# Embedding-row front end run one slot further ahead, with row scaling moved from VectorE to ScalarE

A Trainium2 kernel in raw Bass, reviewed for correctness before it was run.

## The reference

~~~python
import numpy as np
import jax
import jax.numpy as jnp
def _softmax(x, axis=-1):
    return jax.nn.softmax(x, axis=axis)
def _gelu(x):
    return jax.nn.gelu(x, approximate=True)
def _silu(x):
    return jax.nn.silu(x)
def _sigmoid(x):
    return jax.nn.sigmoid(x)
def _layernorm(x, axis=-1, eps=1e-05):
    m = jnp.mean(x, axis=axis, keepdims=True)
    v = jnp.var(x, axis=axis, keepdims=True)
    return (x - m) / jnp.sqrt(v + eps)
def _scatter_add(tgt, idx, src, axis=0):
    return tgt.at[idx].add(src)
def _segment_sum(src, seg, n):
    return jax.ops.segment_sum(src, seg, n)
kernel_name = 'mk_dlrm_tower_d1_rec_r8_89283b'
def setup_inputs(seed: int=0):
    np.random.seed(seed)
    _w = jnp.asarray
    def _rec_inputs():
        import jax
        import jax.numpy as jnp
        _tk = jax.random.key(seed)
        ids = jnp.stack([jax.random.randint(jax.random.fold_in(_tk, 200 + f), (2048,), 0, v, jnp.int32) for f, v in enumerate([12500, 12500, 1000, 1250, 12500, 125000, 1000, 1250, 12500, 1000, 12500, 12500, 1250, 125000, 125000, 12500, 12500, 1000, 1000, 1000, 1250, 1000, 1250, 1250, 1000, 1000])], axis=1)
        tbl_0 = 0.05 * jax.random.normal(jax.random.fold_in(_tk, 500 + 0), (12500, 64), jnp.float32)
        tbl_1 = 0.05 * jax.random.normal(jax.random.fold_in(_tk, 500 + 1), (12500, 64), jnp.float32)
        tbl_2 = 0.05 * jax.random.normal(jax.random.fold_in(_tk, 500 + 2), (1000, 64), jnp.float32)
        tbl_3 = 0.05 * jax.random.normal(jax.random.fold_in(_tk, 500 + 3), (1250, 64), jnp.float32)
        tbl_4 = 0.05 * jax.random.normal(jax.random.fold_in(_tk, 500 + 4), (12500, 64), jnp.float32)
        tbl_5 = 0.05 * jax.random.normal(jax.random.fold_in(_tk, 500 + 5), (125000, 64), jnp.float32)
        tbl_6 = 0.05 * jax.random.normal(jax.random.fold_in(_tk, 500 + 6), (1000, 64), jnp.float32)
        tbl_7 = 0.05 * jax.random.normal(jax.random.fold_in(_tk, 500 + 7), (1250, 64), jnp.float32)
        tbl_8 = 0.05 * jax.random.normal(jax.random.fold_in(_tk, 500 + 8), (12500, 64), jnp.float32)
        tbl_9 = 0.05 * jax.random.normal(jax.random.fold_in(_tk, 500 + 9), (1000, 64), jnp.float32)
        tbl_10 = 0.05 * jax.random.normal(jax.random.fold_in(_tk, 500 + 10), (12500, 64), jnp.float32)
        tbl_11 = 0.05 * jax.random.normal(jax.random.fold_in(_tk, 500 + 11), (12500, 64), jnp.float32)
        tbl_12 = 0.05 * jax.random.normal(jax.random.fold_in(_tk, 500 + 12), (1250, 64), jnp.float32)
        tbl_13 = 0.05 * jax.random.normal(jax.random.fold_in(_tk, 500 + 13), (125000, 64), jnp.float32)
        tbl_14 = 0.05 * jax.random.normal(jax.random.fold_in(_tk, 500 + 14), (125000, 64), jnp.float32)
        tbl_15 = 0.05 * jax.random.normal(jax.random.fold_in(_tk, 500 + 15), (12500, 64), jnp.float32)
        tbl_16 = 0.05 * jax.random.normal(jax.random.fold_in(_tk, 500 + 16), (12500, 64), jnp.float32)
        tbl_17 = 0.05 * jax.random.normal(jax.random.fold_in(_tk, 500 + 17), (1000, 64), jnp.float32)
        tbl_18 = 0.05 * jax.random.normal(jax.random.fold_in(_tk, 500 + 18), (1000, 64), jnp.float32)
        tbl_19 = 0.05 * jax.random.normal(jax.random.fold_in(_tk, 500 + 19), (1000, 64), jnp.float32)
        tbl_20 = 0.05 * jax.random.normal(jax.random.fold_in(_tk, 500 + 20), (1250, 64), jnp.float32)
        tbl_21 = 0.05 * jax.random.normal(jax.random.fold_in(_tk, 500 + 21), (1000, 64), jnp.float32)
        tbl_22 = 0.05 * jax.random.normal(jax.random.fold_in(_tk, 500 + 22), (1250, 64), jnp.float32)
        tbl_23 = 0.05 * jax.random.normal(jax.random.fold_in(_tk, 500 + 23), (1250, 64), jnp.float32)
        tbl_24 = 0.05 * jax.random.normal(jax.random.fold_in(_tk, 500 + 24), (1000, 64), jnp.float32)
        tbl_25 = 0.05 * jax.random.normal(jax.random.fold_in(_tk, 500 + 25), (1000, 64), jnp.float32)
        _rk = jax.random.fold_in(_tk, 7)
        r_dense_t = 7.22013e-05 + 1.00017 * jax.random.normal(jax.random.fold_in(_rk, 101), (2048, 256), jnp.float32)
        W_top1 = 0.0360844 * jax.random.normal(jax.random.fold_in(_tk, 801), (768, 512), jnp.float32)
        W_top2 = 0.0441942 * jax.random.normal(jax.random.fold_in(_tk, 802), (512, 256), jnp.float32)
        W_top3 = 0.0625 * jax.random.normal(jax.random.fold_in(_tk, 803), (256, 1), jnp.float32)
        b_top1 = jnp.zeros((512,), jnp.float32)
        b_top2 = jnp.zeros((256,), jnp.float32)
        return (r_dense_t, ids, tbl_0, tbl_1, tbl_2, tbl_3, tbl_4, tbl_5, tbl_6, tbl_7, tbl_8, tbl_9, tbl_10, tbl_11, tbl_12, tbl_13, tbl_14, tbl_15, tbl_16, tbl_17, tbl_18, tbl_19, tbl_20, tbl_21, tbl_22, tbl_23, tbl_24, tbl_25, W_top1, b_top1, W_top2, b_top2, W_top3)
    r_dense_t, ids, tbl_0, tbl_1, tbl_2, tbl_3, tbl_4, tbl_5, tbl_6, tbl_7, tbl_8, tbl_9, tbl_10, tbl_11, tbl_12, tbl_13, tbl_14, tbl_15, tbl_16, tbl_17, tbl_18, tbl_19, tbl_20, tbl_21, tbl_22, tbl_23, tbl_24, tbl_25, W_top1, b_top1, W_top2, b_top2, W_top3 = _rec_inputs()
    def _L0_rec_setup():
        import jax, jax.numpy as jnp
        import numpy as np
        EPS = 1e-05
        NI = 33
        TRIL_I, TRIL_J = np.tril_indices(NI, k=-1)
        def layer_norm(x, g, b):
            m = jnp.mean(x, axis=-1, keepdims=True)
            v = jnp.mean(jnp.square(x - m), axis=-1, keepdims=True)
            return (x - m) * jax.lax.rsqrt(v + EPS) * g + b
        key = jax.random.key(seed)
        ks = jax.random.split(key, 8)
        B, D_DENSE, N_SP, D_SP = (4096, 256, 26, 64)
        E, PROJ, MAXD, NFLAT = (128, 32, 512, 528)
        dense_t = jax.random.normal(ks[0], (B, D_DENSE), dtype=jnp.float32)
        sparse_t = jax.random.normal(ks[1], (B, N_SP, D_SP), dtype=jnp.float32)
        Wd = jax.random.normal(ks[2], (E, D_DENSE), dtype=jnp.float32) / np.sqrt(D_DENSE)
        Ws = jax.random.normal(ks[3], (E, D_SP), dtype=jnp.float32) / np.sqrt(D_SP)
        Wsi = jax.random.normal(ks[4], (PROJ, N_SP), dtype=jnp.float32) / np.sqrt(N_SP)
        Wl = jax.random.normal(ks[5], (MAXD, NFLAT), dtype=jnp.float32) / np.sqrt(NFLAT)
        gd = jnp.ones((E,), jnp.float32)
        bd = jnp.zeros((E,), jnp.float32)
        gs = jnp.ones((E,), jnp.float32)
        bs = jnp.zeros((E,), jnp.float32)
        gsi = jnp.ones((PROJ,), jnp.float32)
        bsi = jnp.zeros((PROJ,), jnp.float32)
        gl = jnp.ones((MAXD,), jnp.float32)
        bl = jnp.zeros((MAXD,), jnp.float32)
        return {'dense_t': dense_t, 'sparse_t': sparse_t, 'Wd': Wd, 'gd': gd, 'bd': bd, 'Ws': Ws, 'gs': gs, 'bs': bs, 'Wsi': Wsi, 'gsi': gsi, 'bsi': bsi, 'Wl': Wl, 'gl': gl, 'bl': bl, 'dims_in_use': 384}
    _L0_rec_all = _L0_rec_setup()
    _L0_rec_in = {k: v for k, v in _L0_rec_all.items() if k in ('Wd', 'gd', 'bd', 'Ws', 'gs', 'bs', 'Wsi', 'gsi', 'bsi', 'Wl', 'gl', 'bl')}
    del _L0_rec_all
    return {'r_dense_t': r_dense_t, 'ids': ids, 'tbl_0': tbl_0, 'tbl_1': tbl_1, 'tbl_2': tbl_2, 'tbl_3': tbl_3, 'tbl_4': tbl_4, 'tbl_5': tbl_5, 'tbl_6': tbl_6, 'tbl_7': tbl_7, 'tbl_8': tbl_8, 'tbl_9': tbl_9, 'tbl_10': tbl_10, 'tbl_11': tbl_11, 'tbl_12': tbl_12, 'tbl_13': tbl_13, 'tbl_14': tbl_14, 'tbl_15': tbl_15, 'tbl_16': tbl_16, 'tbl_17': tbl_17, 'tbl_18': tbl_18, 'tbl_19': tbl_19, 'tbl_20': tbl_20, 'tbl_21': tbl_21, 'tbl_22': tbl_22, 'tbl_23': tbl_23, 'tbl_24': tbl_24, 'tbl_25': tbl_25, 'W_top1': W_top1, 'b_top1': b_top1, 'W_top2': W_top2, 'b_top2': b_top2, 'W_top3': W_top3, 'L0_rec_Wd': _L0_rec_in['Wd'], 'L0_rec_gd': _L0_rec_in['gd'], 'L0_rec_bd': _L0_rec_in['bd'], 'L0_rec_Ws': _L0_rec_in['Ws'], 'L0_rec_gs': _L0_rec_in['gs'], 'L0_rec_bs': _L0_rec_in['bs'], 'L0_rec_Wsi': _L0_rec_in['Wsi'], 'L0_rec_gsi': _L0_rec_in['gsi'], 'L0_rec_bsi': _L0_rec_in['bsi'], 'L0_rec_Wl': _L0_rec_in['Wl'], 'L0_rec_gl': _L0_rec_in['gl'], 'L0_rec_bl': _L0_rec_in['bl']}
def reference(r_dense_t, ids, tbl_0, tbl_1, tbl_2, tbl_3, tbl_4, tbl_5, tbl_6, tbl_7, tbl_8, tbl_9, tbl_10, tbl_11, tbl_12, tbl_13, tbl_14, tbl_15, tbl_16, tbl_17, tbl_18, tbl_19, tbl_20, tbl_21, tbl_22, tbl_23, tbl_24, tbl_25, W_top1, b_top1, W_top2, b_top2, W_top3, L0_rec_Wd, L0_rec_gd, L0_rec_bd, L0_rec_Ws, L0_rec_gs, L0_rec_bs, L0_rec_Wsi, L0_rec_gsi, L0_rec_bsi, L0_rec_Wl, L0_rec_gl, L0_rec_bl):
    import jax
    import jax.numpy as jnp
    def _L0_rec_ref(dense_t, sparse_t, Wd, gd, bd, Ws, gs, bs, Wsi, gsi, bsi, Wl, gl, bl, dims_in_use):
        import jax, jax.numpy as jnp
        import numpy as np
        EPS = 1e-05
        NI = 33
        TRIL_I, TRIL_J = np.tril_indices(NI, k=-1)
        def layer_norm(x, g, b):
            m = jnp.mean(x, axis=-1, keepdims=True)
            v = jnp.mean(jnp.square(x - m), axis=-1, keepdims=True)
            return (x - m) * jax.lax.rsqrt(v + EPS) * g + b
        x = layer_norm(dense_t @ Wd.T, gd, bd)
        y = layer_norm(jnp.einsum('bnd,ed->bne', sparse_t, Ws), gs, bs)
        y = jnp.einsum('bne,pn->bep', y, Wsi)
        y = layer_norm(y, gsi, bsi)
        y = jnp.swapaxes(y, 1, 2)
        T = jnp.concatenate([x[:, None, :], y], axis=1)
        Z = jnp.einsum('bnd,bmd->bnm', T, T)
        Zflat = Z[:, TRIL_I, TRIL_J]
        out = layer_norm(Zflat @ Wl.T, gl, bl)
        maxd = out.shape[-1]
        mask = (jnp.arange(maxd) < dims_in_use).astype(out.dtype)
        return out * mask
    e = jnp.stack([tbl_0[ids[:, 0]], tbl_1[ids[:, 1]], tbl_2[ids[:, 2]], tbl_3[ids[:, 3]], tbl_4[ids[:, 4]], tbl_5[ids[:, 5]], tbl_6[ids[:, 6]], tbl_7[ids[:, 7]], tbl_8[ids[:, 8]], tbl_9[ids[:, 9]], tbl_10[ids[:, 10]], tbl_11[ids[:, 11]], tbl_12[ids[:, 12]], tbl_13[ids[:, 13]], tbl_14[ids[:, 14]], tbl_15[ids[:, 15]], tbl_16[ids[:, 16]], tbl_17[ids[:, 17]], tbl_18[ids[:, 18]], tbl_19[ids[:, 19]], tbl_20[ids[:, 20]], tbl_21[ids[:, 21]], tbl_22[ids[:, 22]], tbl_23[ids[:, 23]], tbl_24[ids[:, 24]], tbl_25[ids[:, 25]]], axis=1)
    z = _L0_rec_ref(r_dense_t, e, L0_rec_Wd, L0_rec_gd, L0_rec_bd, L0_rec_Ws, L0_rec_gs, L0_rec_bs, L0_rec_Wsi, L0_rec_gsi, L0_rec_bsi, L0_rec_Wl, L0_rec_gl, L0_rec_bl, 384)
    z = z.reshape(z.shape[0], -1)
    h = jnp.concatenate([z, r_dense_t], axis=1)
    h = jnp.maximum(h @ W_top1 + b_top1, 0.0)
    h = jnp.maximum(h @ W_top2 + b_top2, 0.0)
    y = h @ W_top3
    return y
_drawn_inputs = setup_inputs
def setup_inputs(seed=0):
    import zlib
    import numpy as np
    out = dict(_drawn_inputs(seed))
    spreads = {'b_top1': (0.0, 0.1),
     'b_top2': (0.0, 0.1),
     'L0_rec_gd': (1.0, 0.6),
     'L0_rec_bd': (0.0, 0.8),
     'L0_rec_gs': (1.0, 0.6),
     'L0_rec_bs': (0.0, 0.1),
     'L0_rec_gsi': (1.0, 0.2),
     'L0_rec_bsi': (0.0, 0.1),
     'L0_rec_gl': (1.0, 0.2),
     'L0_rec_bl': (0.0, 0.1)}
    factors = {}
    for name, (base, spread) in spreads.items():
        noise = np.random.default_rng([zlib.crc32(name.encode()), seed]).standard_normal(out[name].shape)
        drawn = base * np.exp(spread * noise) if base else spread * noise
        out[name] = jnp.asarray(drawn.astype(out[name].dtype))
    for name, factor in factors.items():
        out[name] = (out[name] * factor).astype(out[name].dtype)
    return out
~~~

## The kernel before

This version passed the check below.

Parts that the change does not touch are left out, as marked.

~~~python
from contextlib import ExitStack
import concourse.bass as bass
from concourse import mybir
BATCH = 2048
N_SPARSE = 26
D_SPARSE = 64
D_DENSE = 256
E_DIM = 128
PROJ = 32
N_FLAT = 528
MAXD = 512
DIMS_IN_USE = 384
H1, H2 = 512, 256
EPS = 1e-05
P = 128
BLK = 128
BLOCKS = BATCH // BLK
TILES = BLK * N_SPARSE // P
CHUNK = 64
CHUNK_TILES = CHUNK * N_SPARSE // P
UNIT = 32
UNITS = BLK // UNIT
BANK_B = 512 // PROJ
SPAN = -(-(P + N_SPARSE - 1) // N_SPARSE)
GROUPS = [(0, 8), (8, 14), (14, 20), (20, 26)]
ITEMS = PROJ + 2
GSLOTS = UNIT // 4
STEPS = 5
LAST = STEPS - 1
STRIPS = [(1, 0, 4, 0, 0), (5, 4, 4, 0, 31), (9, 8, 4, 0, 58), (13, 12, 4, 0, 81), (17, 16, 4, 0, 100),
          (21, 20, 4, 0, 115)]
STRIPS += [(25, 24 + n, 1, LAST, 65 + 7 * n) for n in range(4)] + [(29, 28 + n, 1, LAST, 97 + 3 * n) for n in range(4)]
ROW_SUM, ROW_ONE = 64, 96
BODY = 2 * BLK
PASSES = BATCH // BODY
SLOTS = BODY // UNIT
O_CH = MAXD // P
Z_CH = DIMS_IN_USE // P
D_CH = D_DENSE // P
X_CHUNK = 512
X_CHUNKS = BATCH // X_CHUNK
H2_CH = H2 // P
PACK_DMAS = len(STRIPS) + 2
# ... lines 44 to 47 left out
def build_program(nc, table, ids, dense, size_c, base_c, eye, mask13, sel_p, sel_q,
# ... lines 49 to 53 left out
    ALU = mybir.AluOpType
    ACT = mybir.ActivationFunctionType
    AX = mybir.AxisListType.X
    with ExitStack() as ctx:
        def sb(name, shape, dt=fp32):
            return ctx.enter_context(nc.sbuf_tensor(name, shape, dt))
        def ps(name, shape):
            return ctx.enter_context(nc.psum_tensor(name, shape, fp32))
        def sem(name):
            return ctx.enter_context(nc.semaphore(name))
# ... lines 64 to 339 left out
        def _(pe):
            def transposes(q, k_par, v):
# ... lines 342 to 344 left out
                for m in range(n):
                    src = rows[k_par][:, lo + 2 * m:lo + 2 * m + 2, :].rearrange("p a d -> p (a d)")
                    ins = nc.tensor.transpose(front_ps[:, m * P:(m + 1) * P], src, eye_sb[:])
                ins.then_inc(turned, 1)
            def gram_mm(q, v):
                lo, hi = GROUPS[v]
                pe.wait_ge(turned_sb, q + 1)
                for m in range((hi - lo) // 2):
                    ins = nc.tensor.matmul(front_ps[:, m * P:(m + 1) * P], rows_t[:, m * P:(m + 1) * P], gram[:],
                                           start=True, stop=True)
                ins.then_inc(gram_done, 1)
            def u_mm(u, v):
                pe.wait_ge(rows_low, u + 1)
                wait(pe, u_low, u)
                ch, w = v // 2, v % 2
                for x in range(UNIT // BANK_B):
                    b0 = w * UNIT + x * BANK_B
                    fresh = True
                    for t in range(CHUNK_TILES):
# ... lines 364 to 367 left out
                        for part in (pat_h, pat_l):
# ... lines 369 to 372 left out
                            fresh = False
                ins.then_inc(u_done, 1)
            def y_mm(u, par):
                pe.wait_ge(u_low, u + 1)
                wait(pe, items_done, u)
                for x in range(UNIT // BANK_B):
                    cut = slice(x * BANK_B, (x + 1) * BANK_B)
# ... lines 380 to 383 left out
                    ins = nc.tensor.matmul(y_ps[:, x, :], ws_b[:], low, start=False, stop=True)
                ins.then_inc(y_done, 1)
            def z_mm(u, par):
                pe.wait_ge(items_done, u + 1)
                pe.wait_ge(x_put, u + 1)
                wait(pe, pairs_done, u)
                for g in range(GSLOTS):
                    for j in range(4):
                        t = items[par][:, j * GSLOTS + g, :]
                        ins = nc.tensor.matmul(z_ps[32 * j:32 * j + 32, g * ITEMS:(g + 1) * ITEMS],
                                               t[:, 1:1 + PROJ], t, start=True, stop=True)
                ins.then_inc(z_done, 1)
            def o_mm(i, piece):
                if piece == 0:
                    pe.wait_ge(packed_low, 3 * i + 3)
                    wait(pe, yo_copied, i)
                todo = [(c, st) for c in range(O_CH) for st in range(STEPS)]
                size = -(-len(todo) // 5)
                for c, st in todo[piece * size:(piece + 1) * size]:
# ... lines 403 to 407 left out
                    if st == LAST:
                        ins.then_inc(o_done, 1)
            def ov_mm(i):
                pe.wait_ge(o_squared, O_CH * (i + 1))
                for c in range(O_CH):
                    ins = nc.tensor.matmul(head_ps[:, place(Z_CH), :], ones_sb[:], o_sq[:, c, :],
                                           start=(c == 0), stop=(c == O_CH - 1))
                ins.then_inc(ov_done, 1)
            def h1_mm(i, par, c):
                if c == 0:
# ... lines 418 to 421 left out
                for m in range(Z_CH + D_CH):
                    x = z_sb[:, place(m), :] if m < Z_CH else dense_sb[par][:, m - Z_CH, :]
                    ins = nc.tensor.matmul(head_ps[:, place(c), :], w1_sb[:, m, c * P:(c + 1) * P], x,
                                           start=(m == 0), stop=(m == Z_CH + D_CH - 1))
                ins.then_inc(h1_done, 1)
            def h2_mm(i, c):
                if c == 0:
                    pe.wait_ge(h1_relu, 4 * (i + 1))
                for m in range(4):
                    ins = nc.tensor.matmul(head_ps[:, place(c), :], w2_sb[:, m, c * P:(c + 1) * P], h1_sb[:, m, :],
                                           start=(m == 0), stop=(m == 3))
                ins.then_inc(h2_done, 1)
            def yo_mm(i):
                pe.wait_ge(h2_relu, i + 1)
                for m in range(H2_CH):
                    ins = nc.tensor.matmul(head_ps[0:1, 2, :], w3_sb[:, m:m + 1], h2_sb[:, m, :],
                                           start=(m == 0), stop=(m == H2_CH - 1))
                ins.then_inc(yo_done, 1)
            x_proj = head_ps[:, 0:2, :].rearrange("p a n -> p (a n)")
            x_back = head_ps[:, 2:4, :].rearrange("p a n -> p (a n)")
            def x_mm(c):
                pe.wait_ge(dense_in[c], 16)
                wait(pe, xs_done, c)
                if c == X_CHUNKS - 1:
                    pe.wait_ge(wl_prep, 10)
                for b in range(X_CHUNK // P):
                    for m in range(D_CH):
                        ins = nc.tensor.matmul(x_proj[:, b * P:(b + 1) * P], x_dense[:, m, b * P:(b + 1) * P],
                                               wd_sb[:, m, :], start=(m == 0), stop=(m == D_CH - 1))
                ins.then_inc(x_pe, 1)
            def x_turn(c):
                pe.wait_ge(x_nrm, c + 1)
                for b in range(X_CHUNK // P):
                    ins = nc.tensor.transpose(x_back[:, b * P:(b + 1) * P], x_rows[:, b * P:(b + 1) * P], eye_sb[:])
                ins.then_inc(x_turned, 1)
            def x_sum_mm(c):
                pe.wait_ge(x_done, c + 1)
# ... lines 459 to 469 left out
            def prepare_slot(t):
# ... lines 471 to 478 left out
                if t == 6:
                    pe.wait_ge(wl_prep, 5)
                    pe.wait_ge(xs_done, 3)
                    for st in range(STEPS):
                        ins = nc.tensor.matmul(coef, sel_b[:, st, :], wl_sb[:, st, :],
                                               start=(st == 0), stop=(st == LAST))
                    ins.then_inc(wl_pe, 1)
                    nc.tensor.matmul(x_coef, bc_sb[0:32, :], wl_sb[0:32, LAST, :],
                                     start=True, stop=True).then_inc(wl_pe, 1)
                elif t == 7:
                    pe.wait_ge(wl_prep, 6)
                    nc.tensor.matmul(const, bc_sb[32:64, :], cs_sb[32:64, 0:MAXD],
                                     start=True, stop=True).then_inc(wl_pe, 1)
                elif t == 11:
                    pe.wait_ge(w_in[4], 4 * 16)
                    pe.wait_ge(xs_done, X_CHUNKS)
                    for c in range(4):
                        for m in range(Z_CH):
                            ins = nc.tensor.matmul(head_ps[:, 0, c:c + 1], w1_sb[:, m, c * P:(c + 1) * P],
                                                   bl_sb[:, m:m + 1], start=(m == 0), stop=(m == Z_CH - 1))
                    ins.then_inc(wl_pe, 1)
            def body(i, par):
                for s in range(SLOTS):
                    u = 8 * i + s
                    ahead = not (at_end(i) and s >= 5)
                    y_mm(u, s % 2)
                    if not (at_end(i) and s == SLOTS - 1):
                        u_mm(u + 1, (s + 1) % 4)
                    if ahead:
                        v, h = (s + 3) % 4, (s + 3) // 4
                        pe.wait_ge(gathered[h % 2][v], (i + 1 + h // 2) * 16 * (GROUPS[v][1] - GROUPS[v][0]))
                        transposes(u + 3, h % 2, v)
                    head_slots(i, head_early(par), s)
                    if prepares(i):
                        prepare_slot(u)
                    if ahead:
                        gram_mm(u + 3, v)
                    head_slots(i, head_late(par), s)
                    z_mm(u, s % 2)
            pe.wait_ge(w_in[1], 4 * 16)
            pe.wait_ge(zeroed, 8)
            pe.wait_ge(prep, 2)
            nc.tensor.transpose(y_ps[:, 0, 0:P], ws2[:], eye_sb[:]).then_inc(prep_pe, 1)
            pe.wait_ge(prep, 3)
            nc.tensor.matmul(y_ps[:, 1, 0:P], ws_e[:], ws_e[:], start=True, stop=True).then_inc(prep_pe, 1)
            pe.wait_ge(prep, 7)
            nc.tensor.matmul(u_ps[64:128, 0, 0:PROJ], ones_sb[0:N_SPARSE, 0:64],
                             wsi_sb[0:N_SPARSE, 0, :], start=True, stop=True).then_inc(prep_pe, 1)
            pe.wait_ge(prep, 8)
            x_mm(0)
            x_turn(0)
            x_sum_mm(0)
            for v in range(3):
                pe.wait_ge(gathered[0][v], 16 * (GROUPS[v][1] - GROUPS[v][0]))
                transposes(v, 0, v)
                gram_mm(v, v)
            pe.wait_ge(prep_act, 4)
            pe.wait_ge(prep, 19)
            u_mm(0, 0)
            passes(pe, body)
            for i, par in ((PASSES, 0), (PASSES + 1, 1)):
                for s in range(SLOTS):
                    head_slots(i, head_early(par), s)
                    head_slots(i, head_late(par), s)
        @block.scalar
        def _(act):
            def turn_copy(q, v):
                n = (GROUPS[v][1] - GROUPS[v][0]) // 2 * P
                act.wait_ge(turned, q + 1)
                wait(act, gram_done, q)
                nc.scalar.activation(rows_t[:, 0:n], front_ps[:, 0:n], ACT.Copy).then_inc(turned_sb, 1)
            def row_std_f(q, v):
                n = GROUPS[v][1] - GROUPS[v][0]
                act.wait_ge(gram_sum, q + 1)
                wait(act, row_invd, q)
                nc.scalar.activation(row_std[:, 0:n], row_var[:, 0:n], ACT.Sqrt, bias=eps_sb[:],
                                     scale=1.0 / E_DIM).then_inc(row_stdd, 1)
            def rows_high_f(q, v):
                lo, hi = GROUPS[v]
                act.wait_ge(rows_scaled, q + 1)
                wait(act, u_done, q - (2 if v < 3 else 3))
                nc.scalar.activation(rows_s[:, lo:hi, 0, :], rows_f[:, 0:hi - lo, :],
                                     ACT.Copy).then_inc(rows_high, 1)
            def u_high_f(u, par):
                act.wait_ge(u_done, u + 1)
                wait(act, y_done, u - 1)
                nc.scalar.activation(u_h[par][:].rearrange("p b q -> p (b q)"),
                                     u_ps[:].rearrange("p a n -> p (a n)"), ACT.Copy).then_inc(u_high, 1)
            def put_x(u, par, i, h, v):
                wait(act, z_done, u - 1)
                src = x_t[:, bass.ds(i * BODY, BODY)].rearrange("p (j h v g) -> p h v j g", j=4, h=2, v=4)[:, h, v]
                nc.scalar.activation(items[par][:, :, 0].rearrange("p (j g) -> p j g", j=4), src,
                                     ACT.Copy).then_inc(x_put, 1)
            def y_square(u):
                act.wait_ge(y_done, u + 1)
                wait(act, y_summed, u)
                nc.scalar.activation(y_sq[:].rearrange("p b q -> p (b q)"),
                                     y_ps[:].rearrange("p a n -> p (a n)"), ACT.Square).then_inc(y_squared, 1)
            def y_std_f(u):
                act.wait_ge(y_summed, u + 1)
                wait(act, y_invd, u)
                nc.scalar.activation(y_std[:], y_sum[:], ACT.Sqrt, bias=eps_sb[:],
                                     scale=1.0 / PROJ).then_inc(y_stdd, 1)
            def z_copy(u, par, s):
                act.wait_ge(z_done, u + 1)
                nc.scalar.activation(
                    pairs[par][:, :, s * GSLOTS:(s + 1) * GSLOTS].rearrange("p q g -> p g q"),
                    z_ps[:, 0:GSLOTS * ITEMS].rearrange("p (g q) -> p g q", q=ITEMS),
                    ACT.Copy).then_inc(pairs_done, 1)
            def sum_put_f(i):
                nc.scalar.activation(packed[ROW_SUM:ROW_SUM + 1, LAST, :],
                                     x_sum[:, bass.ds(i * BODY, BODY)], ACT.Copy).then_inc(sum_put, 1)
            def packed_high_f(i, part):
                if part == 0:
                    act.wait_ge(repacked, (i + 1) * PACK_DMAS * 16)
                    act.wait_ge(sum_put, i + 1)
                steps = slice(STEPS * part // 3, STEPS * (part + 1) // 3)
                nc.scalar.activation(packed_h[:, steps, :], packed[:, steps, :], ACT.Copy).then_inc(packed_high, 1)
            def o_square(i, c):
                act.wait_ge(o_done, O_CH * i + c + 1)
                nc.scalar.activation(o_sq[:, c, :], head_ps[:, place(c), :], ACT.Square).then_inc(o_squared, 1)
            def o_std_f(i):
                act.wait_ge(ov_done, i + 1)
                nc.scalar.activation(o_std, head_ps[:, place(Z_CH), :], ACT.Sqrt, bias=eps_sb[:],
                                     scale=1.0 / MAXD).then_inc(o_stdd, 1)
            def h1_act(i, c):
                act.wait_ge(h1_done, 4 * i + c + 1)
                nc.scalar.activation(h1_sb[:, c, :], head_ps[:, place(c), :], ACT.Relu, bias=b1f[:, c:c + 1]).then_inc(h1_relu, 1)
            def h2_act(i):
                act.wait_ge(h2_done, H2_CH * (i + 1))
                for c in range(H2_CH):
                    ins = nc.scalar.activation(h2_sb[:, c, :], head_ps[:, place(c), :], ACT.Relu, bias=b2_sb[:, c:c + 1])
                ins.then_inc(h2_relu, 1)
            def yo_copy(i):
                act.wait_ge(yo_done, i + 1)
                nc.scalar.activation(y_out[:, bass.ds(i * BODY, BODY)], head_ps[0:1, 2, :],
                                     ACT.Copy).then_inc(yo_copied, 1)
            head_early = {0: [(2, lambda j: o_square(j, 3))], 1: [(1, sum_put_f)], 3: [(2, lambda j: h1_act(j, 1))],
                          4: [(2, lambda j: h1_act(j, 3)), (1, lambda j: packed_high_f(j, 1))], 5: [(2, h2_act)],
                          7: [(1, lambda j: o_square(j, 1))]}
            head_late = {0: [(2, o_std_f)], 2: [(2, lambda j: h1_act(j, 0))],
                         3: [(2, lambda j: h1_act(j, 2)), (1, lambda j: packed_high_f(j, 0))],
                         4: [(1, lambda j: packed_high_f(j, 2))], 5: [(2, yo_copy)], 6: [(1, lambda j: o_square(j, 0))],
                         7: [(1, lambda j: o_square(j, 2))]}
            def prepare_slot(t):
                if t in x_slots:
                    x_square(x_slots[t])
                elif t - 1 in x_slots:
                    x_copy(x_slots[t - 1])
                elif t - 2 in x_slots:
                    x_sum_copy(x_slots[t - 2])
                if t in (8, 9):
                    act.wait_ge(wl_prep, 10)
                    nc.scalar.activation(wl_h[:, halves[t - 8], :], wl_sb[:, halves[t - 8], :],
                                         ACT.Copy).then_inc(wl_act, 1)
            def body(i, par):
                for s in range(SLOTS):
                    u = 8 * i + s
                    split = not (at_end(i) and s >= 6)
                    head_slots(i, head_early, s)
                    if prepares(i) and u - 1 in x_slots:
                        x_std_f(x_slots[u - 1])
                    if not (at_start(i) and s == 0):
                        z_copy(u - 1, par if s else 1 - par, (s - 1) % 8)
                    put_x(u, s % 2, i, s // 4, s % 4)
                    if split:
                        row_std_f(u + 2, (s + 2) % 4)
                    y_square(u)
                    if split:
                        rows_high_f(u + 2, (s + 2) % 4)
                    if not (at_end(i) and s == SLOTS - 1):
                        u_high_f(u + 1, 1 - s % 2)
                    y_std_f(u)
                    if not (at_end(i) and s >= 5):
                        turn_copy(u + 3, (s + 3) % 4)
                    head_slots(i, head_late, s)
                    if prepares(i):
                        prepare_slot(u)
            x_proj = head_ps[:, 0:2, :].rearrange("p a n -> p (a n)")
            x_back = head_ps[:, 2:4, :].rearrange("p a n -> p (a n)")
            def x_square(c):
                act.wait_ge(x_pe, c + 1)
                wait(act, x_summed, c)
                nc.scalar.activation(x_sq, x_proj, ACT.Square).then_inc(x_sqd, 1)
            def x_std_f(c):
                act.wait_ge(x_summed, c + 1)
                wait(act, x_invd, c)
                nc.scalar.activation(x_std[:], x_var[:], ACT.Sqrt, bias=eps_sb[:],
                                     scale=1.0 / E_DIM).then_inc(x_stdd, 1)
            def x_copy(c):
                act.wait_ge(x_turned, c + 1)
                nc.scalar.activation(x_t[:, c * X_CHUNK:(c + 1) * X_CHUNK], x_back, ACT.Identity, bias=bd_sb[:],
                                     scale=gd_sb[:]).then_inc(x_done, 1)
            def x_sum_copy(c):
                act.wait_ge(xs_pe, c + 1)
                nc.scalar.activation(x_sum[:, c * X_CHUNK:(c + 1) * X_CHUNK], x_proj[64:65, :],
                                     ACT.Copy).then_inc(xs_done, 1)
            act.wait_ge(zeroed, 8)
            act.wait_ge(w_in[2], 6 * 16)
            nc.scalar.activation(bs_h[:], bs_sb[:], ACT.Copy).then_inc(prep_act, 1)
            act.wait_ge(prep, 6)
            nc.scalar.activation(ws_h[:], ws_g[:], ACT.Copy).then_inc(prep_act, 1)
            act.wait_ge(prep_pe, 3)
            nc.scalar.activation(wss_h[64:128, :], u_ps[64:128, 0, 0:PROJ], ACT.Copy).then_inc(prep_act, 1)
            act.wait_ge(prep, 9)
            nc.scalar.activation(pat_h[:], pat[:], ACT.Copy).then_inc(prep_act, 1)
            x_square(0)
            x_std_f(0)
            x_copy(0)
            x_sum_copy(0)
            for v in range(3):
                turn_copy(v, v)
                if v < 2:
                    row_std_f(v, v)
                    rows_high_f(v, v)
            act.wait_ge(prep, 19)
            u_high_f(0, 0)
            act.wait_ge(w_in[5], 3 * 16)
            passes(act, body)
            z_copy(UNITS * BLOCKS - 1, 1, 7)
            for i in (PASSES, PASSES + 1):
                for s in range(SLOTS):
                    head_slots(i, head_early, s)
                    head_slots(i, head_late, s)
        @block.vector
        def _(dve):
            V = nc.vector
            def gram_reduce(q, k_par, v):
                lo, hi = GROUPS[v]
                n = hi - lo
                pr = prod[:, 0:n * D_SPARSE].rearrange("p (t d) -> p t d", d=D_SPARSE)
                dve.wait_ge(gram_done, q + 1)
                V.tensor_tensor(pr, front_ps[:, 0:n * D_SPARSE].rearrange("p (t d) -> p t d", d=D_SPARSE),
                                rows[k_par][:, lo:hi, :], ALU.mult).then_inc(gram_prod, 1)
                dve.wait_ge(gram_prod, q + 1)
                V.tensor_reduce(out=row_var[:, 0:n], in_=pr, axis=AX, op=ALU.add).then_inc(gram_sum, 1)
            def scale_rows(q, k_par, v):
                lo, hi = GROUPS[v]
                n = hi - lo
                dve.wait_ge(row_stdd, q + 1)
                V.reciprocal(row_inv[:, 0:n], row_std[:, 0:n]).then_inc(row_invd, 1)
                dve.wait_ge(row_invd, q + 1)
                wait(dve, rows_low, q)
                V.tensor_tensor(rows_f[:, 0:n, :], rows[k_par][:, lo:hi, :],
                                row_inv[:, 0:n].unsqueeze(2).to_broadcast([P, n, D_SPARSE]),
                                ALU.mult).then_inc(rows_scaled, 1)
            def rows_low_f(q, v):
                lo, hi = GROUPS[v]
                dve.wait_ge(rows_high, q + 1)
                V.tensor_tensor(rows_s[:, lo:hi, 1, :], rows_f[:, 0:hi - lo, :],
                                rows_s[:, lo:hi, 0, :].bitcast(fp32), ALU.subtract).then_inc(rows_low, 1)
            def u_low_f(u, par):
                dve.wait_ge(u_high, u + 1)
                wait(dve, y_done, u - 1)
                V.tensor_tensor(u_l[par][0:64].rearrange("p b q -> p (b q)"),
                                u_ps[0:64].rearrange("p a n -> p (a n)"),
                                u_h[par][0:64].rearrange("p b q -> p (b q)").bitcast(fp32),
                                ALU.subtract).then_inc(u_low, 1)
            def y_reduce(u):
                dve.wait_ge(y_squared, u + 1)
                wait(dve, y_stdd, u)
                V.tensor_reduce(out=y_sum[:], in_=y_sq[:], axis=AX, op=ALU.add).then_inc(y_summed, 1)
            def normalise(u, par):
                dve.wait_ge(y_stdd, u + 1)
                V.reciprocal(y_inv[:], y_std[:]).then_inc(y_invd, 1)
                dve.wait_ge(y_invd, u + 1)
                wait(dve, z_done, u - 1)
                V.tensor_tensor(items[par][:, :, 1:1 + PROJ], y_ps[:].rearrange("p a (b q) -> p (a b) q", q=PROJ),
                                y_inv[:].unsqueeze(2).to_broadcast([P, UNIT, PROJ]), ALU.mult).then_inc(items_done, 1)
            def packed_low_f(i, part):
                dve.wait_ge(packed_high, 3 * i + part + 1)
# ... lines 750 to 756 left out
            def z_norm(i):
                dve.wait_ge(o_invd, 2 * (i + 1))
                V.tensor_tensor(z_sb[:], head_ps[:, 0:Z_CH, :], o_inv.unsqueeze(1).to_broadcast([P, Z_CH, BODY]),
                                ALU.mult).then_inc(zn_done, 1)
            x_proj = head_ps[:, 0:2, :].rearrange("p a n -> p (a n)")
            def x_reduce(c):
                dve.wait_ge(x_sqd, c + 1)
                wait(dve, x_stdd, c)
                V.tensor_reduce(out=x_var[:], in_=x_sq.rearrange("p (b e) -> p b e", e=E_DIM), axis=AX,
                                op=ALU.add).then_inc(x_summed, 1)
                dve.wait_ge(x_summed, c + 1)
            def x_norm(c):
                dve.wait_ge(x_stdd, c + 1)
                V.reciprocal(x_inv[:], x_std[:]).then_inc(x_invd, 1)
                dve.wait_ge(x_invd, c + 1)
                wait(dve, x_turned, c)
                V.tensor_tensor(x_rows.rearrange("p (b e) -> p b e", e=E_DIM),
                                x_proj.rearrange("p (b e) -> p b e", e=E_DIM),
                                x_inv[:].unsqueeze(2).to_broadcast([P, X_CHUNK // P, E_DIM]),
                                ALU.mult).then_inc(x_nrm, 1)
            head_early = {1: [(2, lambda j: o_inv_f(j, 1))], 4: [(1, lambda j: packed_low_f(j, 0))]}
            head_late = {0: [(2, lambda j: o_inv_f(j, 0))], 1: [(2, z_norm)],
                         4: [(1, lambda j: packed_low_f(j, 1)), (1, lambda j: packed_low_f(j, 2))]}
            def prepare_slot(t):
# ... lines 781 to 784 left out
                if t in (0, 1):
# ... lines 786 to 788 left out
                    if t == 1:
                        dve.wait_ge(wl_sum, 2)
                        V.tensor_scalar(wl_mean[:], wl_mean[:], 1.0 / MAXD, None, ALU.mult).then_inc(wl_sum, 1)
                        V.tensor_tensor(fac[:], ga_sb[:], gb_sb[:], ALU.mult).then_inc(wl_sum, 1)
                elif t in (2, 3):
                    dve.wait_ge(wl_sum, 4)
# ... lines 795 to 797 left out
                elif t == 4:
                    sel = [P, STEPS, PROJ]
                    V.tensor_tensor(sel_a, selp_sb, bq_sb[:].unsqueeze(2).to_broadcast(sel),
                                    ALU.mult).then_inc(wl_prep, 1)
                    V.tensor_tensor(sel_b, selq_sb, bp_sb[:].unsqueeze(2).to_broadcast(sel),
                                    ALU.mult).then_inc(wl_prep, 1)
                    dve.wait_ge(wl_prep, 4)
                    V.tensor_tensor(sel_b, sel_b, sel_a, ALU.add).then_inc(wl_prep, 1)
# ... lines 806 to 808 left out
                if t in (6, 7):
                    half = wl_sb[:, halves[t - 6], :]
                    V.tensor_tensor(half, half, fac[:, halves[t - 6]].unsqueeze(2).to_broadcast(
                        [P, half.shape[1], MAXD]), ALU.mult).then_inc(wl_prep, 1)
                if t == 7:
                    dve.wait_ge(wl_pe, 3)
                    dve.wait_ge(wl_prep, 8)
                    V.tensor_scalar(wl_sb[32:64, LAST, :], cs_sb[32:64, 0:MAXD], ga_sb[32:64, LAST:STEPS], None, ALU.mult)
                    V.tensor_copy(wl_sb[ROW_SUM:ROW_SUM + 1, LAST, :], x_coef).then_inc(wl_prep, 1)
                    V.tensor_scalar(wl_sb[ROW_ONE:ROW_ONE + 1, LAST, :], const, float(E_DIM) / 2.0, None,
                                    ALU.mult).then_inc(wl_prep, 1)
                elif t in (9, 10):
                    half = halves[t - 9]
                    dve.wait_ge(wl_act, t - 8)
                    V.tensor_tensor(wl_l[:, half, :], wl_sb[:, half, :], wl_h[:, half, :].bitcast(fp32),
                                    ALU.subtract).then_inc(wl_prep, 1)
                elif t == 11:
                    dve.wait_ge(wl_pe, 4)
                    V.tensor_tensor(b1f[:], head_ps[:, 0, 0:4], b1_sb[:], ALU.add).then_inc(wl_prep, 1)
                    V.tensor_tensor(w1_sb[:, 0:Z_CH, :], w1_sb[:, 0:Z_CH, :],
                                    gl_sb[:].unsqueeze(2).to_broadcast([P, Z_CH, H1]), ALU.mult).then_inc(wl_prep, 1)
            def body(i, par):
                for s in range(SLOTS):
                    u = 8 * i + s
                    split = not (at_end(i) and s >= 6)
                    h, v = (s + 2) // 4 % 2, (s + 2) % 4
                    if split:
                        gram_reduce(u + 2, h, v)
                        scale_rows(u + 2, h, v)
                    head_slots(i, head_early, s)
                    if prepares(i) and u - 1 in x_slots:
                        x_norm(x_slots[u - 1])
                    y_reduce(u)
                    if split:
                        rows_low_f(u + 2, v)
                    normalise(u, s % 2)
                    if not (at_end(i) and s == SLOTS - 1):
                        u_low_f(u + 1, 1 - s % 2)
                    head_slots(i, head_late, s)
                    if prepares(i):
                        prepare_slot(u)
            V.memset(eps_sb[:], EPS).then_inc(zeroed, 1)
            V.memset(ones_sb[:], 1.0).then_inc(zeroed, 1)
            V.memset(gram[:], 0.0).then_inc(zeroed, 1)
            V.memset(packed[64:128, LAST, :], 0.0).then_inc(zeroed, 1)
            V.memset(packed[96:128, 0:LAST, :], 0.0).then_inc(zeroed, 1)
            V.memset(items[0][:, :, ITEMS - 1], 1.0).then_inc(zeroed, 1)
            V.memset(items[1][:, :, ITEMS - 1], 1.0).then_inc(zeroed, 1)
            dve.wait_ge(zeroed, 7)
            V.memset(packed[ROW_ONE:ROW_ONE + 1, LAST, :], 1.0).then_inc(zeroed, 1)
            dve.wait_ge(w_in[0], 3 * 16)
            three = [P, BLOCKS * 2, CHUNK_TILES]
            def by_tile(t):
# ... lines 862 to 866 left out
            dve.wait_ge(ids_ready, 2)
            V.tensor_tensor(by_tile(ids_g), by_tile(ids_f), const(size_sb), ALU.mult).then_inc(ids_ready, 1)
            dve.wait_ge(ids_ready, 3)
            V.tensor_tensor(ids_f[:], ids_raw[:], ids_g[:], ALU.add).then_inc(ids_ready, 1)
# ... lines 871 to 878 left out
            dve.wait_ge(sums, 1)
            V.tensor_scalar(ws_mean[:], ws_mean[:], 1.0 / E_DIM, None, ALU.mult).then_inc(prep, 1)
            dve.wait_ge(prep, 1)
            V.tensor_scalar(ws2[:], ws2[:], ws_mean[:], None, ALU.subtract).then_inc(prep, 1)
# ... lines 883 to 888 left out
            dve.wait_ge(w_in[2], 6 * 16)
            V.tensor_tensor(ws_g[:], ws2[:], gs_sb[:], ALU.mult).then_inc(prep, 1)
            dve.wait_ge(sums, 2)
            V.tensor_scalar(wsi_mean[:], wsi_mean[:], 1.0 / PROJ, None, ALU.mult).then_inc(sums, 1)
            V.tensor_reduce(out=wd_mean[:], in_=wd_sb[:], axis=AX, op=ALU.add).then_inc(sums, 1)
            dve.wait_ge(sums, 4)
            V.tensor_tensor(wsi_sb[:], wsi_sb[:], wsi_mean[:].unsqueeze(2).to_broadcast(
                [P, CHUNK_TILES, PROJ]), ALU.subtract).then_inc(prep, 1)
            V.tensor_scalar(wd_mean[:], wd_mean[:], 1.0 / E_DIM, None, ALU.mult).then_inc(sums, 1)
            dve.wait_ge(sums, 5)
            V.tensor_tensor(wd_sb[:], wd_sb[:], wd_mean[:].unsqueeze(2).to_broadcast([P, D_CH, E_DIM]),
# ... lines 900 to 902 left out
            V.tensor_tensor(pat[:], wsi_sb[:].unsqueeze(2).to_broadcast(four),
                            mask_sb[:].unsqueeze(3).to_broadcast(four), ALU.mult).then_inc(prep, 1)
            dve.wait_ge(prep_act, 3)
            for h in range(2):
# ... lines 907 to 910 left out
            dve.wait_ge(prep, 12)
            for h in range(2):
                V.tensor_copy(u_l[h][96:128], wss_l[96:128, :].unsqueeze(1).to_broadcast(
                    [32, UNIT, PROJ])).then_inc(prep, 1)
            V.tensor_tensor(ws_l[:], ws_g[:], ws_h[:].bitcast(fp32), ALU.subtract).then_inc(prep, 1)
            V.tensor_copy(ws_b[0:64, :], ws_h[0:64, :].bitcast(fp32)).then_inc(prep, 1)
            V.tensor_tensor(bs_t[:], bs_sb[:], bs_h[:].bitcast(fp32), ALU.subtract).then_inc(sums, 1)
            V.tensor_scalar(bs_u[:], bs_h[:].bitcast(fp32), pick_sb[:, 0:1], None, ALU.mult).then_inc(sums, 1)
            dve.wait_ge(sums, 7)
            V.tensor_scalar(bs_t[:], bs_t[:], pick_sb[:, 1:2], None, ALU.mult).then_inc(prep, 1)
            dve.wait_ge(prep, 17)
            V.tensor_tensor(ws_b[64:128, :], bs_t[64:128, :], bs_u[64:128, :], ALU.add).then_inc(prep, 1)
            x_reduce(0)
            dve.wait_ge(prep_act, 4)
            V.tensor_tensor(pat_l[:], pat[:], pat_h[:].bitcast(fp32), ALU.subtract).then_inc(prep, 1)
            x_norm(0)
            for v in range(2):
                gram_reduce(v, 0, v)
                scale_rows(v, 0, v)
                rows_low_f(v, v)
            u_low_f(0, 0)
            passes(dve, body)
            for i in (PASSES, PASSES + 1):
                for s in range(SLOTS):
                    head_slots(i, head_early, s)
                    head_slots(i, head_late, s)
def kernel(**inputs):
    import numpy as np
    import concourse.bacc as bacc
    from concourse import mybir as _mybir
    from concourse.bass_utils import run_bass_kernel_spmd as run
    a = {k: np.asarray(v) for k, v in inputs.items()}
    f32 = np.float32
    tile_rows = np.arange(CHUNK * N_SPARSE).reshape(CHUNK_TILES, P).T
    of_table, of_sample = tile_rows % N_SPARSE, tile_rows // N_SPARSE
    sizes = np.array([a[f"tbl_{n}"].shape[0] for n in range(N_SPARSE)])
    firsts = np.concatenate([[0], np.cumsum(sizes)[:-1]])
    first_of = np.array([tile_first(t) for t in range(CHUNK_TILES)])
    mask = (of_sample - first_of)[:, :, None] == np.arange(SPAN)[None, None, :]
# ... lines 950 to 1006 left out
    for name, v in given.items():
        v = np.ascontiguousarray(v)
        arrays[f"in_{name}"] = v
        args[name] = nc.dram_tensor(f"in_{name}", v.shape, _mybir.dt.from_np(v.dtype), kind="ExternalInput").ap()
    out = nc.dram_tensor("out_y", (1, BATCH), _mybir.dt.float32, kind="ExternalOutput").ap()
    spill = nc.dram_tensor("spill", (2, ITEMS, PROJ, BODY), _mybir.dt.float32, kind="Internal").ap()
# ... lines 1013 to 1017 left out
~~~

## The change

The row pipeline (transpose, Gram product, variance, inverse deviation, scaling, high half) is advanced so that each slot `u` transposes unit `u + 4` and normalises unit `u + 3`. The multiply of gathered rows by their inverse deviation leaves VectorE and becomes one ScalarE `Copy` per tile with a per-partition `scale`. VectorE keeps the Gram product, the reduction, the reciprocal and the low half. The prologue gains one more unit, and the last pass stops the front stages one slot earlier.

~~~diff
--- before.py
+++ after.py
@@ -499,21 +499,21 @@
                     ins.then_inc(wl_pe, 1)
             def body(i, par):
                 for s in range(SLOTS):
                     u = 8 * i + s
-                    ahead = not (at_end(i) and s >= 5)
+                    ahead = not (at_end(i) and s >= 4)
                     y_mm(u, s % 2)
                     if not (at_end(i) and s == SLOTS - 1):
                         u_mm(u + 1, (s + 1) % 4)
                     if ahead:
-                        v, h = (s + 3) % 4, (s + 3) // 4
+                        v, h = s % 4, s // 4 + 1
                         pe.wait_ge(gathered[h % 2][v], (i + 1 + h // 2) * 16 * (GROUPS[v][1] - GROUPS[v][0]))
-                        transposes(u + 3, h % 2, v)
+                        transposes(u + 4, h % 2, v)
                     head_slots(i, head_early(par), s)
                     if prepares(i):
                         prepare_slot(u)
                     if ahead:
-                        gram_mm(u + 3, v)
+                        gram_mm(u + 4, v)
                     head_slots(i, head_late(par), s)
                     z_mm(u, s % 2)
             pe.wait_ge(w_in[1], 4 * 16)
             pe.wait_ge(zeroed, 8)
@@ -534,8 +534,11 @@
                 gram_mm(v, v)
             pe.wait_ge(prep_act, 4)
             pe.wait_ge(prep, 19)
             u_mm(0, 0)
+            pe.wait_ge(gathered[0][3], 16 * (GROUPS[3][1] - GROUPS[3][0]))
+            transposes(3, 0, 3)
+            gram_mm(3, 3)
             passes(pe, body)
             for i, par in ((PASSES, 0), (PASSES + 1, 1)):
                 for s in range(SLOTS):
                     head_slots(i, head_early(par), s)
@@ -552,8 +555,16 @@
                 act.wait_ge(gram_sum, q + 1)
                 wait(act, row_invd, q)
                 nc.scalar.activation(row_std[:, 0:n], row_var[:, 0:n], ACT.Sqrt, bias=eps_sb[:],
                                      scale=1.0 / E_DIM).then_inc(row_stdd, 1)
+            def rows_scale_f(q, k_par, v):
+                lo, hi = GROUPS[v]
+                act.wait_ge(row_invd, q + 1)
+                wait(act, rows_low, q)
+                for t in range(lo, hi):
+                    ins = nc.scalar.activation(rows_f[:, t - lo, :], rows[k_par][:, t, :], ACT.Copy,
+                                               scale=row_inv[:, t - lo:t - lo + 1])
+                ins.then_inc(rows_scaled, 1)
             def rows_high_f(q, v):
                 lo, hi = GROUPS[v]
                 act.wait_ge(rows_scaled, q + 1)
                 wait(act, u_done, q - (2 if v < 3 else 3))
@@ -633,25 +644,26 @@
                                          ACT.Copy).then_inc(wl_act, 1)
             def body(i, par):
                 for s in range(SLOTS):
                     u = 8 * i + s
-                    split = not (at_end(i) and s >= 6)
+                    h, v = (s + 3) // 4 % 2, (s + 3) % 4
                     head_slots(i, head_early, s)
                     if prepares(i) and u - 1 in x_slots:
                         x_std_f(x_slots[u - 1])
                     if not (at_start(i) and s == 0):
                         z_copy(u - 1, par if s else 1 - par, (s - 1) % 8)
                     put_x(u, s % 2, i, s // 4, s % 4)
-                    if split:
-                        row_std_f(u + 2, (s + 2) % 4)
+                    if not (at_end(i) and s >= 5):
+                        row_std_f(u + 3, v)
                     y_square(u)
-                    if split:
-                        rows_high_f(u + 2, (s + 2) % 4)
                     if not (at_end(i) and s == SLOTS - 1):
                         u_high_f(u + 1, 1 - s % 2)
                     y_std_f(u)
+                    if not (at_end(i) and s >= 4):
+                        turn_copy(u + 4, s % 4)
                     if not (at_end(i) and s >= 5):
-                        turn_copy(u + 3, (s + 3) % 4)
+                        rows_scale_f(u + 3, h, v)
+                        rows_high_f(u + 3, v)
                     head_slots(i, head_late, s)
                     if prepares(i):
                         prepare_slot(u)
             x_proj = head_ps[:, 0:2, :].rearrange("p a n -> p (a n)")
@@ -687,13 +699,14 @@
             x_copy(0)
             x_sum_copy(0)
             for v in range(3):
                 turn_copy(v, v)
-                if v < 2:
-                    row_std_f(v, v)
-                    rows_high_f(v, v)
+                row_std_f(v, v)
+                rows_scale_f(v, 0, v)
+                rows_high_f(v, v)
             act.wait_ge(prep, 19)
             u_high_f(0, 0)
+            turn_copy(3, 3)
             act.wait_ge(w_in[5], 3 * 16)
             passes(act, body)
             z_copy(UNITS * BLOCKS - 1, 1, 7)
             for i in (PASSES, PASSES + 1):
@@ -711,18 +724,13 @@
                 V.tensor_tensor(pr, front_ps[:, 0:n * D_SPARSE].rearrange("p (t d) -> p t d", d=D_SPARSE),
                                 rows[k_par][:, lo:hi, :], ALU.mult).then_inc(gram_prod, 1)
                 dve.wait_ge(gram_prod, q + 1)
                 V.tensor_reduce(out=row_var[:, 0:n], in_=pr, axis=AX, op=ALU.add).then_inc(gram_sum, 1)
-            def scale_rows(q, k_par, v):
-                lo, hi = GROUPS[v]
-                n = hi - lo
+            def invert_rows(q, v):
+                n = GROUPS[v][1] - GROUPS[v][0]
                 dve.wait_ge(row_stdd, q + 1)
+                wait(dve, rows_scaled, q)
                 V.reciprocal(row_inv[:, 0:n], row_std[:, 0:n]).then_inc(row_invd, 1)
-                dve.wait_ge(row_invd, q + 1)
-                wait(dve, rows_low, q)
-                V.tensor_tensor(rows_f[:, 0:n, :], rows[k_par][:, lo:hi, :],
-                                row_inv[:, 0:n].unsqueeze(2).to_broadcast([P, n, D_SPARSE]),
-                                ALU.mult).then_inc(rows_scaled, 1)
             def rows_low_f(q, v):
                 lo, hi = GROUPS[v]
                 dve.wait_ge(rows_high, q + 1)
                 V.tensor_tensor(rows_s[:, lo:hi, 1, :], rows_f[:, 0:hi - lo, :],
@@ -829,19 +837,18 @@
                                     gl_sb[:].unsqueeze(2).to_broadcast([P, Z_CH, H1]), ALU.mult).then_inc(wl_prep, 1)
             def body(i, par):
                 for s in range(SLOTS):
                     u = 8 * i + s
-                    split = not (at_end(i) and s >= 6)
-                    h, v = (s + 2) // 4 % 2, (s + 2) % 4
-                    if split:
-                        gram_reduce(u + 2, h, v)
-                        scale_rows(u + 2, h, v)
+                    if not (at_end(i) and s >= 5):
+                        h, v = (s + 3) // 4 % 2, (s + 3) % 4
+                        gram_reduce(u + 3, h, v)
+                        invert_rows(u + 3, v)
                     head_slots(i, head_early, s)
                     if prepares(i) and u - 1 in x_slots:
                         x_norm(x_slots[u - 1])
                     y_reduce(u)
-                    if split:
-                        rows_low_f(u + 2, v)
+                    if not (at_end(i) and s >= 6):
+                        rows_low_f(u + 2, (s + 2) % 4)
                     normalise(u, s % 2)
                     if not (at_end(i) and s == SLOTS - 1):
                         u_low_f(u + 1, 1 - s % 2)
                     head_slots(i, head_late, s)
@@ -925,10 +932,12 @@
             V.tensor_tensor(pat_l[:], pat[:], pat_h[:].bitcast(fp32), ALU.subtract).then_inc(prep, 1)
             x_norm(0)
             for v in range(2):
                 gram_reduce(v, 0, v)
-                scale_rows(v, 0, v)
+                invert_rows(v, v)
                 rows_low_f(v, v)
+            gram_reduce(2, 0, 2)
+            invert_rows(2, 2)
             u_low_f(0, 0)
             passes(dve, body)
             for i in (PASSES, PASSES + 1):
                 for s in range(SLOTS):
~~~

## The check

The check is the build for the chip, then a run in the instruction-level simulator with its race detector on. The run must end, and the outputs must be finite and agree with the reference within bounds. The ways it can end:

A. it passes
B. a data race: two accesses to the same memory (SBUF, PSUM or DRAM) that nothing orders, a PSUM bank conflict among them
C. a semaphore race: a wait that different increments can meet, or an increment or clear that is not ordered with a wait and can change what the wait sees
D. deadlock or hang: instructions wait on each other for ever, whether the build finds the cycle, the simulator stops, or the run times out
E. NaN or inf turns up in an output or on the way
F. wrong values: finite, but they differ from the reference by more than the check allows
G. a read of memory that was never written or still holds another tile's data, or an access out of bounds
H. the build refuses the kernel: no space, an operand or instruction that the hardware rules do not allow, or a check of the builder such as low-precision accumulation
I. the chip stops the program with an error

## The review, before the run

Each slot of the new schedule runs in this order.
- PE: `y_mm(u)`, `u_mm(u+1)`, `transposes(u+4)`, head, `gram_mm(u+4)`, `z_mm(u)`.
- ScalarE: `row_std_f(u+3)`, `y_square(u)`, `u_high_f(u+1)`, `y_std_f(u)`, `turn_copy(u+4)`, `rows_scale_f(u+3)`, `rows_high_f(u+3)`.
- VectorE: `gram_reduce(u+3)`, `invert_rows(u+3)`, `y_reduce(u)`, `rows_low_f(u+2)`, `normalise(u)`, `u_low_f(u+1)`.

**`row_inv` (new cross-engine buffer).** VectorE writes it and ScalarE reads it. The read waits on `row_invd >= q+1`. The overwrite waits on the new `wait(dve, rows_scaled, q)`. Safe.

**`rows_f`.** ScalarE now writes it, after `wait(act, rows_low, q)`, so VectorE has finished with unit q-1. `rows_high_f` still waits on `rows_scaled >= q+1`, carried by the last activation of the tile loop. `h2_act` already uses that form.

**`row_var`, `row_std`, `prod`.** `invert_rows(q)` keeps the `row_stdd` wait ahead of the next `gram_reduce`. `row_std_f` keeps `wait(act, row_invd, q)`. Safe.

**`rows_s`.** Group v is last read by `u_mm(q-3)` for v < 3 and by `u_mm(q-4)` for v = 3. The waits for `u_done` of q-2 and q-3 match that at any lead. At slot u they ask for at most u+1, and `u_high_f(u+1)` has already seen u+2.

**`front_ps`, `rows_t`.** `turn_copy` waits on `gram_done >= q`, and `gram_mm` waits on `turned_sb`. The wait inside `transposes` is not shown. It must cover VectorE's read of unit q-1, which `gram_reduce(u+3)` now performs first in slot u. This is the old relation moved by one.

**`rows` and the gathers.** The gather's own wait is not shown. It had to follow the old scaling read, so it uses `rows_scaled` or something later. `rows_scaled` still rises once per unit. ScalarE raises it after `row_invd`, which follows VectorE's product and PE's transpose. Unit u+4 has `v = s % 4` and `h = s // 4 + 1`. For h = 2 the wait is buffer 0 at `(i+2)*16*n`, which is correct.

**Deadlock, steady state.** `rows_scale_f(u+3)` needs `rows_low >= u+3`, from VectorE slot u. That step needs `rows_high(u+2)` from ScalarE slot u-1 and `y_squared(u)`, issued earlier in the same slot. `invert_rows(u+3)` needs `rows_scaled >= u+3`, from ScalarE slot u-1. `gram_reduce(u+3)` needs PE slot u-1. No edge points forward. ScalarE reaches its late head work without needing PE's head work of that slot.

**Prologue.** Units 0 to 2 go through inversion, scaling and the high half. VectorE finishes the low half of 0 and 1. `rows_scale_f(2)` needs `rows_low >= 2`, which holds. `transposes(3)` follows `u_mm(0)`, and ScalarE runs `u_high_f(0)` before `turn_copy(3)`, in matching order. Slot 0 then starts with `gram_done` at 4.

**Last pass, u = 56 + s.** Transposes end at s = 3, so unit 63. Variance and scaling end at s = 4, also 63. `rows_low_f` ends at s = 5, also 63. Each semaphore gets 64 increments.

**Lost incidental ordering.** PE slot 4 of the last pass no longer waits on `turned_sb`. Head work sharing `head_ps` banks might have leaned on that. The tail passes `PASSES` and `PASSES + 1` run the same head lists with no body waits and passed before, so that ordering is explicit.

**Operands and numerics.** The slices are [P, 64] in and out, and the scale is [P, 1]. The Trainium skill's "ScalarE: Activation LUTs" says scale may be a per-partition pointer and that the affine is one fused multiply-add, so with zero bias it is the old product. Bias stays at its default under `Copy`.

Least trusted: `ACT.Copy` with a pointer `scale`. The one earlier pointer scale shown uses `ACT.Identity`. After it come the unseen gather waits.

A 88%, B 3%, C 1%, D 3%, E 0.5%, F 1%, G 0.5%, H 2.5%, I 0.5%

Forecast: A.

## The result

The version passed the check.

## Which parts matter

Each of these was run through the same check:

- the change without its part at lines 515 to 538 (from `gram_mm(u + 3, v)`) of the kernel before: deadlocked ("DeadlockException: Deadlock detected! / simulate(): machine quiescent with 15 timeline(s) still parked — deadlock: /   core 0 I-4918: parked on SemWait { wait: SyncWait { sync_type: semaphore, id: 141, ant_name: Some("turned"), wait_mode: sem_ge_imm, wait_value: Some(4), wait_reg: None }, receive_overhead_ns: 4 }")

## Why

The change holds because every row stage except `rows_low_f`, which stays at `u + 2`, moved by one whole unit, and the prologue supplies the extra unit for each stage that moved.

**The prologue unit.** The one run with a part left out decides this place. Lines 515 to 538 hold two edits: `gram_mm(u + 3, v)` becoming `gram_mm(u + 4, v)`, and the inserted `transposes(3, 0, 3)` and `gram_mm(3, 3)`, with their wait on `gathered[0][3]`, before `passes(pe, body)`. Without them the simulator stopped with a wait on `turned` for value 4.

The shown wait of that form is `act.wait_ge(turned, q + 1)` with q = 3. That is `turn_copy(3, 3)`, which stands in the ScalarE prologue after `u_high_f(0, 0)` and before `passes(act, body)`. In that variant the PE prologue issues `transposes` for units 0, 1 and 2, so `turned` stands at 3. The next increment lies in PE slot 0, in `transposes(4)`, with the old `gram_mm(3)` after it. ScalarE waits for PE, and PE never completed those transposes.

The likely PE wait is the one that keeps unit 4 from overwriting `front_ps` before VectorE has read unit 3. VectorE would be at `dve.wait_ge(gram_done, q + 1)` for unit 3, and the matmul that satisfies it stands behind PE's own wait. Those lines of `transposes` are left out and the message does not print PE's wait. The hang does show that PE is held there or earlier. With nothing in the way, `turned` would have reached 4.

In the full version PE issues `u_mm(0, 0)`, `transposes(3)`, `gram_mm(3)`, then slot 0. ScalarE issues `u_high_f(0, 0)`, `turn_copy(3, 3)`, then slot 0. The two orders agree.

**Counts.** Eight passes of eight slots give 64 units.
- `turned`: 4 in the prologue and 60 in the loop (`s >= 4` drops four).
- `row_invd` and `rows_scaled`: 3 and 61.
- `rows_low`: 2 and 62.

**`row_inv`.** VectorE writes it and ScalarE now reads it. `act.wait_ge(row_invd, q + 1)` orders the read, and `wait(dve, rows_scaled, q)` orders the next write. The second restates an order that the `row_stdd` wait already carries: ScalarE issues `row_std_f(q)` after the `rows_scaled` wait in `rows_high_f(q-1)`. The version without it was not run.

**`rows_f`.** The writer is now ScalarE. `wait(act, rows_low, q)` holds it until VectorE has finished subtracting for the unit before. Dropping it would put a write beside that read (not run).

**`rows_s`.** The unchanged `wait(act, u_done, q - (2 if v < 3 else 3))` bounds the overwrite by unit, not by slot, so it fits the new lead. At slot u, q = u + 3 asks for at most u + 1. The matching `u_mm(u)` was issued one slot earlier, so the wait cannot close a cycle.

**Order in ScalarE.** `turn_copy(u + 4)` stands before `rows_scale_f(u + 3)`. PE's `gram_mm(u + 4)` is therefore not held behind that slot's wait for `rows_low`. The opposite order was not run.

**Numerics.** `ACT.Copy` with `scale=row_inv[...]` replaces a broadcast multiply. The outputs stayed within the bounds, so the simulator applies the scale per partition.

The evidence does not settle the left-out waits of the gathers and of `transposes`. No run isolates the `rows_scaled`, `rows_low` or `row_invd` waits. The one deadlock covers two edits at once, and nothing shown tells whether the change is faster.

## On a chip

`rows_scale_f` raises `rows_scaled` only on its last activation, so a chip run also depends on the earlier tiles' writes having landed by then; the Trainium skill's "TensorE: Matmul & The Clock Gate" calls the ScalarE queue strict FIFO, and the kernel's `h2_act` already uses the form. That `ACT.Copy` takes a `[P, 1]` scale on silicon with the same result rests on the skill's general account of ACTIVATE, and no chip run is shown.

## The review in hindsight

The forecast was right. The deciding step was the prologue paragraph: "`transposes(3)` follows `u_mm(0)`, and ScalarE runs `u_high_f(0)` before `turn_copy(3)`, in matching order. Slot 0 then starts with `gram_done` at 4." The run without that part deadlocked on `turned` at 4, the count that this paragraph secures. The review also inferred that the unseen wait inside `transposes` must cover VectorE's read of the unit before, and the hang agrees with that.

One step is thinner than it reads. The steady-state argument makes `rows_scale_f(u+3)` depend on `rows_low_f(u+2)` and lists only `rows_high` and `y_squared` behind it. VectorE's early head work and `x_norm` also stand before `rows_low_f` in the slot, so `rows_scale_f(u+3)` waits behind them too. That dependence is not new for ScalarE: in both versions `y_std_f(u)` waits for `y_reduce(u)`, which stands behind the same work. The visible cases close: `packed_low_f(j, 0)` in slot 4 needs a `packed_high` from ScalarE's slot 3, and `x_norm` needs `x_std_f`, which ScalarE runs early in the same slot.

The place named least trusted, `ACT.Copy` with a pointer scale, gave no trouble.

## What to carry to other kernels

When a software pipeline is moved one unit ahead, check that the prologue of every engine issues the extra unit for each stage that moved, in an order the engines share, before the loop starts. Here the run without PE's share of it, which also kept the old `gram_mm(u + 3, v)`, stopped on the first missing count. Count prologue plus loop increments for each semaphore up to the total number of units. When a stage moves to another engine, list each buffer it touches and find one wait for the read and one for the next overwrite.
